# A change to a kernel

A Trainium2 kernel in raw Bass for eight cores. Each change is traced through the code before it is run; then its result is given, and at the end why.

## The inputs

From the reference program:

~~~python
kernel_name = 'mk_seq_preln_d2_jaxref_1024_0c33b2'
~~~

The reference program's inputs, by name, type and shape, before any split over the cores:

~~~text
L0_attn_x: float32 [8, 2048, 1024]
L0_attn_Wqkv: float32 [3072, 1024]
L0_attn_bqkv: float32 [3072]
L0_attn_Wo: float32 [1024, 1024]
L0_attn_bo: float32 [1024]
L0_ffn_W1: float32 [4096, 1024]
L0_ffn_b1: float32 [4096]
L0_ffn_W2: float32 [1024, 4096]
L0_ffn_b2: float32 [1024]
L1_attn_Wq: float32 [1024, 256]
L1_attn_Wk: float32 [1024, 256]
L1_attn_Wv: float32 [1024, 1024]
L1_attn_Wo: float32 [1024, 1024]
L1_ffn_w_gate: int32 [3072, 1024]
L1_ffn_w_up: int32 [3072, 1024]
L1_ffn_w_down: int32 [1024, 3072]
~~~

## The kernel

This version passes the check below. Parts that the changes do not touch are left out, as marked.

~~~python
import itertools
import math
from contextlib import ExitStack
import numpy as np
import concourse.bass as bass
import concourse.mybir as mybir
from concourse.bass_utils import run_bass_kernel_spmd
F32 = mybir.dt.float32
BF16 = mybir.dt.bfloat16
I32 = mybir.dt.int32
AF = mybir.ActivationFunctionType
AL = mybir.AluOpType
AX = mybir.AxisListType
D = 1024
NFC = 8
FF = 4096
# ... lines 17 to 30 left out
def host_prepare(inputs):
# ... lines 32 to 43 left out
    H["wo0"] = _tile_km(np.asarray(inputs["L0_attn_Wo"], f32).T)
# ... lines 45 to 62 left out
def build_program(T=2048):
    NT = T // 512
    NTT = T // 128
# ... lines 66 to 69 left out
    NKT = T // 128
# ... lines 71 to 74 left out
    NB = 8 * NT
    nc = bass.Bass("TRN2", target_bir_lowering=False)
    st = ExitStack()
    dram = {"x": nc.dram_tensor("x", [128, NFC * T], F32, kind="ExternalInput").ap()}
    for nm, shp, dt in [
        ("wq0", [8, 128, 1024], F32), ("wk0", [8, 128, 1024], F32), ("wv0", [128, 8 * 1024], F32),
        ("bq0", [128, 8], F32), ("bk0", [128, 8], F32), ("bv0", [128, 8], F32),
        ("wo0", [128, 8 * 1024], F32), ("bo0", [128, 8], F32),
# ... lines 83 to 88 left out
    ]:
        dram[nm] = nc.dram_tensor(nm, shp, dt, kind="ExternalInput").ap()
    dram["out"] = nc.dram_tensor("out", [128, NFC * T], F32, kind="ExternalOutput").ap()
    dram["w1b"] = nc.dram_tensor("w1b", [NFC, 128, FF], BF16, kind="Internal").ap()
    dram["w2b"] = nc.dram_tensor("w2b", [NK0, 128, D], BF16, kind="Internal").ap()
    dram["den"] = nc.dram_tensor("den", [NB, 1024], F32, kind="Internal").ap()
    dram["rden"] = nc.dram_tensor("rden", [NB, 1024], F32, kind="Internal").ap()
    def sem(name):
        return st.enter_context(nc.semaphore(name))
    def sbuf(name, shp, dt, stk=st):
        return stk.enter_context(nc.sbuf_tensor(name, shp, dt))
# ... lines 100 to 103 left out
    ONES_F = sbuf("ONES_F", [128, 128], F32)
    ONES_M = sbuf("ONES_M", [128, 128], BF16)
    BLK = sbuf("BLK", [128, 128], BF16)
    TRIL = sbuf("TRIL", [128, 128], BF16)
    IDN = sbuf("IDN", [128, 128], BF16)
    IOTA = sbuf("IOTA", [128, 128], F32)
    BQ = sbuf("BQ", [128, 8], F32)
    BQ8 = sbuf("BQ8", [128, 8], F32)
    BK = sbuf("BK", [128, 8], F32)
    BV = sbuf("BV", [128, 8], BF16)
    BO = sbuf("BO", [128, 8], F32)
    BO2 = sbuf("BO2", [128, 8], F32)
    B1 = sbuf("B1", [128, NK0], F32)
    B2 = sbuf("B2", [128, 8], F32)
# ... lines 118 to 124 stand in the diff
    RS1 = sbuf("RS1", [128, 1], F32)
    THRV = sbuf("THRV", [128, 2], F32)
    X = sbuf("X", [128, NFC * T], F32)
    place = [nc.sbuf_base - 4 * NFC * T]
    def at(name, cols, dt, off=None):
        o = place[0] if off is None else off
        t = nc.alloc_sbuf_tensor_at(name, [128, cols], dt, offset=o)
        if off is None:
            place[0] = o + cols * (2 if dt is BF16 else 4)
        return t
    V0 = at("V0", NTT * 8 * 192, BF16)
    QP = [at(f"QP{i}", T, BF16) for i in range(2)]
    KP = [at(f"KP{i}", T, BF16) for i in range(2)]
    assert place[0] == nc.sbuf_base
    o_y = place[0]
    Y = at("Y0", NFC * T, BF16)
# ... lines 141 to 148 stand in the diff
    WTB = [at(f"WTB{i}", 1024, BF16) for i in range(4)]
    QS = at("QS", T, BF16)
    KS = at("KS", T, BF16)
    WQP = [at(f"WQP{i}", 1024, BF16) for i in range(2)]
    WKP = [at(f"WKP{i}", 1024, BF16) for i in range(2)]
    o_wv = place[0]
    WV = [at(f"WV{i}", 8 * 512, BF16) for i in range(2)]
    WO0 = at("WO0", 8 * 1024, BF16, o_wv)
    XB = [at(f"XB{i}", NFC * 512, BF16, o_y + i * 2 * NFC * 512) for i in range(NT)]
    XSQ = [at(f"XSQ{i}", NFC * 512, BF16, o_w + i * 2 * NFC * 512) for i in range(2)]
    MB = [at(f"MB{i}", 512, BF16, o_p + i * 6144) for i in range(2)]
    RR = [at(f"RR{i}", 512, BF16, o_p + i * 6144 + 1024) for i in range(2)]
    UU = [at(f"UU{i}", 512, F32, o_p + i * 6144 + 2048) for i in range(2)]
    WW = [at(f"WW{i}", 512, F32, o_p + i * 6144 + 4096) for i in range(2)]
    v5 = V0.rearrange("p (t r g d) -> p t r g d", t=NTT, r=8, g=3)
    def xs(c, tc):
        return X[:, c * T + tc * 512: c * T + tc * 512 + 512]
# ... lines 166 to 169 left out
    d_x = [sem(f"d_x{i}") for i in range(NT)]
# ... lines 171 to 176 left out
    l_w = sem("l_w")
    l_r = sem("l_r")
    l_app = sem("l_app")
    ak_mm = sem("ak_mm")
    ak_ev = sem("ak_ev")
    av_mm = sem("av_mm")
    av_ev = sem("av_ev")
    n_sq = sem("n_sq")
    an_mm = sem("an_mm")
# ... lines 186 to 199 stand in the diff
    def load_v(e, hf):
        e.dma_start(WV[hf].rearrange("p (c f) -> p c f", f=512),
                    dram["wv0"].rearrange("p (c f) -> p c f", f=1024)[:, :, hf * 512:(hf + 1) * 512]
                    ).then_inc(d_wv[hf], 16)
    with ExitStack() as ps:
        PM = [psum(f"PM{i}", [128, 512], F32, ps) for i in range(2)]
        PE2 = [psum(f"PE2{i}", [128, 512], F32, ps) for i in range(2)]
        PKQ = psum("PKQ", [128, 1024], F32, ps)
        PV0 = psum("PV0", [128, 1024], F32, ps)
        def start_pool(e):
            xv = dram["x"].rearrange("p (c t) -> p c t", c=NFC)
            def load_x(tc):
                e.dma_start(XB[tc].rearrange("p (c t) -> p c t", c=NFC),
# ... lines 213 to 223 stand in the diff
                   allow_small_or_imprecise_dtypes=True)
            e.dma_start(BV[:, :], dram["bv0"]).then_inc(d_bv, 16)
        def start_sp(e):
            e.dma_start(BQ[:, :], dram["bq0"]).then_inc(d_b, 16)
            e.dma_start(BK[:, :], dram["bk0"]).then_inc(d_b, 16)
            e.dma_start(BO[:, :], dram["bo0"]).then_inc(d_b, 16)
            e.dma_start(B1[:, :], dram["b1"]).then_inc(d_b, 16)
            e.dma_start(B2[:, :], dram["b2"]).then_inc(d_b, 16)
        def start_pe(e):
            def stats(tc):
                e.wait_ge(d_x[tc], 16)
# ... lines 235 to 247 left out
            for tc in range(NT):
# ... lines 249 to 253 left out
                for w, WB in enumerate((WKP[0], WQP[0])):
                    if tc > 0:
                        e.wait_ge(ak_ev, 2 * tc - 1 + w)
                    for c in range(NFC):
                        i = e.matmul(PKQ[:, w * 512:(w + 1) * 512], WB[:, c * 128:(c + 1) * 128],
                                     x0s(c, tc * 512, 512), start=(c == 0), stop=(c == NFC - 1))
                    i.then_inc(ak_mm, 1)
                if tc == 0:
                    e.wait_ge(d_wv[0], 16)
                for tt in range(4 * tc, 4 * tc + 4):
                    if tt >= 2:
                        e.wait_ge(av_ev, tt - 1)
                    for c in range(NFC):
                        i = e.matmul(PV0[:, (tt % 2) * 512:(tt % 2) * 512 + 512],
                                     x0s(c, tt * 128, 128), WV[0][:, c * 512:(c + 1) * 512],
# ... lines 269 to 290 stand in the diff
                    e.wait_ge(av_mm, tt + 1)
                    e.activation(ev_v(tt, 0),
                                 PV0[:, (tt % 2) * 512:(tt % 2) * 512 + 512].rearrange(
                                     "p (r g d) -> p r g d", r=4, g=2),
                                 AF.Copy).then_inc(av_ev, 1)
            for tc in range(NT):
                b = tc % 2
                e.wait_ge(l_st, tc + 1)
                if tc >= 2:
                    e.wait_ge(l_app, tc - 1)
                e.activation(MB[b][:, :], PM[b][:, :], AF.Copy)
                e.activation(UU[b][:, :], PM[b][:, :], AF.Square).then_inc(l_u, 1)
                e.wait_ge(l_w, tc + 1)
                e.activation(WW[b][:, :], WW[b][:, :], AF.Ln, bias=CB[:, 0:1])
                e.drain()
                e.activation(RR[b][:, :], WW[b][:, :], AF.Exp, scale=-0.5).then_inc(l_r, 1)
                if tc > 0:
# ... lines 308 to 316 stand in the diff
            e.memset(ONES_M[:, :], 1.0 / 1024.0)
            e.memset(BLK[:, :], 0.0)
            e.drain()
            e.memset(BLK[0:64, 0:64], 1.0)
# ... lines 321 to 327 stand in the diff
                    e.wait_ge(l_st, tc - 1)
                e.tensor_mul(XSQ[tc % 2][:, :], XB[tc][:, :], XB[tc][:, :]).then_inc(l_sq, 1)
            def keys(tc):
                if tc == 0:
                    e.wait_ge(d_b, 16 * 5)
                    e.tensor_scalar_mul(BQ8[:, :], BQ[:, :], 0.125)
                    e.drain()
                e.wait_ge(ak_mm, 2 * tc + 1)
                ev_k(e, KP[0][:, tc * 512:(tc + 1) * 512], PKQ[:, 0:512], 0).then_inc(ak_ev, 1)
                e.wait_ge(ak_mm, 2 * tc + 2)
                ev_q(e, QP[0][:, tc * 512:(tc + 1) * 512], PKQ[:, 512:1024], 0).then_inc(ak_ev, 1)
            square(0)
            for tc in range(NT):
# ... lines 341 to 343 left out
                if tc + 1 < NT:
                    square(tc + 1)
                e.wait_ge(l_u, tc + 1)
                e.tensor_sub(WW[b][:, :], PE2[b][:, :], UU[b][:, :]).then_inc(l_w, 1)
                e.tensor_sub(xl, xb, MB[b][:, :].unsqueeze(1).broadcast_to([128, NFC, 512]))
                e.drain()
                e.wait_ge(l_r, tc + 1)
                e.tensor_mul(xl, xl, RR[b][:, :].unsqueeze(1).broadcast_to([128, NFC, 512])
                             ).then_inc(l_app, 1)
# ... lines 353 to 376 stand in the diff
            blk.tensor(start_pe)
            blk.scalar(start_act)
            blk.vector(start_dve)
    d_sl = [sem(f"d_sl{i}") for i in range(3)]
    d_st = [sem(f"d_st{i}") for i in range(4)]
    d_dn = sem("d_dn")
    d_dt = sem("d_dt")
    d_rs = sem("d_rs")
    d_rb = sem("d_rb")
    d_wo0 = sem("d_wo0")
    d_xr = [sem(f"d_xr{i}") for i in range(NT)]
    s_s = sem("s_s")
    s_exp = sem("s_exp")
    s_pv = sem("s_pv")
    af_mm = sem("af_mm")
    f_ev = sem("f_ev")
    po_ev = sem("po_ev")
    s_rc = sem("s_rc")
    s_nrm = sem("s_nrm")
    t_sum = sem("t_sum")
    t_tot = sem("t_tot")
    t_cmp = sem("t_cmp")
    o_mm = sem("o_mm")
    o_ev = sem("o_ev")
    NSTEP = NB * NKT
    FILL = []
    nv = 0
    for b in range(NB):
        pr, qc = divmod(b, NT)
# ... lines 406 to 424 stand in the diff
        S = psum("S", [128, 2048], F32, ps)
        G = [psum("G0", [128, 1024], F32, ps), psum("G1", [128, 1024], F32, ps)]
        w1q = dram["w1"].rearrange("c p (q f) -> c q p f", f=1024)
        w1bq = dram["w1b"].rearrange("c p (q f) -> c q p f", f=1024)
        def slab(w, s):
            return w1q[s // 4, s % 4] if w == 0 else dram["w2"][s]
        def slab_b(w, s):
            return w1bq[s // 4, s % 4] if w == 0 else dram["w2b"][s]
        def attn_pe(e):
            def scores(i):
                b, kt = divmod(i, NKT)
                pr, qc = divmod(b, NT)
# ... lines 437 to 443 stand in the diff
                                 QP[pr % 2][64 * aa:64 * aa + 64, qc * 512:(qc + 1) * 512],
                                 start=True, stop=True)
                m.then_inc(s_s, 1)
            def values(i):
                b, kt = divmod(i, NKT)
                pr = b // NT
                e.wait_ge(s_exp, i + 1)
                if kt == 0:
                    if b >= 2:
                        e.wait_ge(po_ev, b - 1)
                    if b >= 1:
                        e.wait_ge(f_ev, FBASE[b])
                for aa in range(2):
                    v0 = kt * 8 * 192 + pr * 192 + 64 * aa
                    m = e.matmul(G[b % 2][:, aa * 512:(aa + 1) * 512], V0[:, v0:v0 + 128],
                                 P[i % 4][:, aa * 512:(aa + 1) * 512],
                                 start=(kt == 0), stop=(kt == NKT - 1))
                m.then_inc(s_pv, 1)
            def fill(b):
                nx = b // NT + 1
                pool = G[(b + 1) % 2]
                if b > 0:
# ... lines 466 to 476 stand in the diff
                        WB = WKP[nx % 2] if kind == "K" else WQP[nx % 2]
                        if kind == "K" and a == 0:
                            e.wait_ge(d_wqk[nx % 2], 32 * (nx // 2 + 1))
                        for c in range(NFC):
                            m = e.matmul(px, WB[:, c * 128:(c + 1) * 128],
                                         x0s(c, a * 512, 512), start=(c == 0), stop=(c == NFC - 1))
                            if c < NFC - 1:
                                yield
                        m.then_inc(af_mm, 1)
                    elif kind == "V":
                        if a == 0:
                            e.wait_ge(d_wv[1], 16)
                        for c in range(NFC):
                            m = e.matmul(px, x0s(c, a * 128, 128), WV[1][:, c * 512:(c + 1) * 512],
                                         start=(c == 0), stop=(c == NFC - 1))
                            if c < NFC - 1:
                                yield
                        m.then_inc(af_mm, 1)
# ... lines 495 to 523 stand in the diff
                                    yield
                        m.then_inc(af_mm, 1)
                    yield
            scores(0)
            scores(1)
            for b in range(NB):
                pieces = fill(b) if FILL[b] else iter(())
                total = sum(SIZE[k] for k, _ in FILL[b])
                done = 0
                for kt in range(NKT):
                    i = b * NKT + kt
                    if i + 2 < NSTEP:
                        scores(i + 2)
                    values(i)
                    want = min(total, max(total * (kt - 2) // 12, kt - 2)) if kt < 14 else total
                    while done < want:
                        next(pieces)
                        done += 1
                for _ in pieces:
                    pass
            for g in range(NFC * NT):
                tc, fc = divmod(g, NFC)
                if fc == 0:
                    e.wait_ge(s_nrm, NB - NT + tc + 1)
                if g >= 4:
                    e.wait_ge(o_ev, g - 3)
                elif g == 0:
                    e.wait_ge(s_exp, NSTEP)
                for c in range(NFC):
                    m = e.matmul(S[:, (g % 4) * 512:(g % 4) * 512 + 512],
                                 WO0[:, c * 1024 + fc * 128: c * 1024 + fc * 128 + 128],
                                 Y[:, c * T + tc * 512: c * T + tc * 512 + 512],
                                 start=(c == 0), stop=(c == NFC - 1))
                m.then_inc(o_mm, 1)
        def attn_act(e):
            for i in range(NSTEP):
                b, kt = divmod(i, NKT)
                pr, qc = divmod(b, NT)
# ... lines 562 to 577 stand in the diff
                    for s in range(32):
                        n = w * 64 + s
                        e.wait_ge(d_sl[n % 3], 16 * (n // 3 + 1))
                        e.reduce_sum(RACC[:, s:s + 1], WSL[n % 3][:, :], axis=AX.X,
                                     apply_absolute_value=True).then_inc(t_sum, 1)
                        if s == 31:
                            e.drain()
                            e.reduce_sum(RS1[:, 0:1], RACC[:, 0:32], axis=AX.X)
                            e.drain().then_inc(t_tot, 1)
                        yield
                    for s in range(32):
                        n = w * 64 + 32 + s
                        m = w * 32 + s
                        e.wait_ge(d_sl[n % 3], 16 * (n // 3 + 1))
# ... lines 592 to 597 stand in the diff
                        e.drain().then_inc(t_cmp, 1)
                        yield
# ... lines 600 to 606 stand in the diff
            def normalize(b):
# ... lines 608 to 616 stand in the diff
                nx = b // NT + 1
                pool = G[(b + 1) % 2]
                px = pool[:, (j % 2) * 512:(j % 2) * 512 + 512]
                e.wait_ge(af_mm, FBASE[b] + j + 1)
                if kind == "K":
                    ev_k(e, KP[nx % 2][:, a * 512:(a + 1) * 512], px, nx).then_inc(f_ev, 1)
                    if a == NT - 1:
                        e.drain()
                        e.tensor_mul(KS[:, :], KP[nx % 2][:, :], KP[nx % 2][:, :]).then_inc(n_sq, 1)
                elif kind == "Q":
                    ev_q(e, QP[nx % 2][:, a * 512:(a + 1) * 512], px, nx).then_inc(f_ev, 1)
                    if a == NT - 1:
                        e.drain()
                        e.tensor_mul(QS[:, :], QP[nx % 2][:, :], QP[nx % 2][:, :]).then_inc(n_sq, 1)
                elif kind == "V":
# ... lines 632 to 652 stand in the diff
                    e.drain()
# ... lines 654 to 685 stand in the diff
                tc, fc = divmod(g, NFC)
                e.wait_ge(o_mm, g + 1)
                if fc == 0:
                    e.wait_ge(d_xr[tc], 16)
                e.scalar_tensor_tensor(xs(fc, tc), S[:, (g % 4) * 512:(g % 4) * 512 + 512],
                                       BO2[:, fc:fc + 1], xs(fc, tc), AL.add, AL.add
                                       ).then_inc(o_ev, 1)
        def attn_pool(e):
            e.tensor_single_scalar(TRIL[:, :], IOTA[:, :], 0.0, AL.is_ge)
            e.tensor_single_scalar(IDN[:, :], IOTA[:, :], 0.0, AL.is_equal)
            e.tensor_single_scalar(HMASK[:, :], IOTA16[:, :], 0.0, AL.is_le)
            e.tensor_single_scalar(IOTA16[:, :], IOTA16[:, :], -16.0, AL.is_gt)
            e.drain()
            e.tensor_mul(HMASK[:, :], HMASK[:, :], IOTA16[:, :])
            def load_slab(n):
                w, r = divmod(n, 64)
                e.dma_start(WSL[n % 3][:, :], slab(w, r % 32)).then_inc(d_sl[n % 3], 16)
# ... lines 703 to 715 stand in the diff
                else:
                    m = w * 32 + r - 32
                    e.wait_ge(t_cmp, m + 1)
# ... lines 719 to 735 stand in the diff
                e.dma_start(DT[:, :], dram["den"][b].rearrange("(p f) -> p f", f=8)
                            ).then_inc(d_dt, 16)
                e.wait_ge(s_rc, b + 1)
# ... lines 739 to 749 stand in the diff
            blk.scalar(attn_act)
            blk.vector(attn_dve)
            blk.gpsimd(attn_pool)
            blk.sync(attn_sp)
    ln_cast = sem("ln_cast")
    ln_sq = sem("ln_sq")
    ln_sA = sem("ln_sA")
    ln_sB = sem("ln_sB")
# ... lines 758 to 763 left out
    def ln_phase(XLN, which):
        k0 = which * NT
        with ExitStack() as ps:
# ... lines 767 to 772 left out
            RB = sbuf("lnRB" + sfx, [128, 512], BF16, ps)
# ... lines 774 to 802 left out
            def act(e):
                for tc in range(NT):
# ... lines 805 to 807 left out
                    for c in range(NFC):
                        i = e.activation(blk8(XB, c), xs(c, tc), AF.Copy)
                    i.then_inc(ln_cast, 1)
                    e.wait_ge(ln_mom, k + 1)
                    e.activation(lnwS, wS, AF.Ln, scale=2.0 ** -20, bias=CB[0:1, 0:1])
                    e.drain()
                    e.activation(rS, lnwS, AF.Exp, scale=-0.5).then_inc(ln_rs, 1)
                    e.wait_ge(ln_bc, k + 1)
                    e.activation(RB[:, :], psR[:, :], AF.Copy)
                    e.activation(MRB[:, :], psM[:, :], AF.Copy).then_inc(ln_bev, 1)
            def dve(e):
                for tc in range(NT):
# ... lines 820 to 828 left out
                    e.drain()
                    e.tensor_mul(uS, sS, sS)
                    e.drain()
# ... lines 832 to 836 left out
                    e.drain()
                    e.tensor_copy(RBF[:, 512:1024], mrS).then_inc(ln_row, 1)
                    e.wait_ge(ln_bev, k + 1)
                    for c in range(NFC):
                        e.tensor_mul(blk8(TMPA, c), blk8(XB, c), RB[:, :])
                    e.drain()
# ... lines 843 to 850 left out
    def proj_phase(which, W, bias, d_w, loads):
# ... lines 852 to 855 left out
        with ExitStack() as ps:
            PWO = psum(f"PWO{which}", [128, 1024], F32, ps)
            T1 = sbuf(f"T1{which}", [128, 1024], F32, ps)
            def pe(e):
                e.wait_ge(d_w, loads)
                for g in range(NG):
                    fc, tc = divmod(g, NT)
                    if g >= 2:
                        e.wait_ge(w_ev, g - 1)
                    for c in range(NFC):
                        i = e.matmul(PWO[:, (g % 2) * 512:(g % 2) * 512 + 512],
                                     W[:, c * 1024 + fc * 128: c * 1024 + fc * 128 + 128],
                                     Y[:, c * T + tc * 512: c * T + tc * 512 + 512],
                                     start=(c == 0), stop=(c == NFC - 1))
                    i.then_inc(w_mm, 1)
            def act(e):
                for g in range(NG):
                    fc, tc = divmod(g, NT)
# ... lines 874 to 878 left out
                    if bias is None:
                        e.activation(t1, pw, AF.Copy).then_inc(w_ev, 1)
                    else:
                        e.activation(t1, pw, AF.Identity, bias=bias[:, fc:fc + 1]).then_inc(w_ev, 1)
            def dve(e):
                for g in range(NG):
                    fc, tc = divmod(g, NT)
                    e.wait_ge(w_ev, g + 1)
                    e.tensor_add(xs(fc, tc), xs(fc, tc),
                                 T1[:, (g % 2) * 512:(g % 2) * 512 + 512]).then_inc(w_add, 1)
            def pool(e):
                if which == 0:
                    e.dma_start(W[:, :], dram["wo0"]).then_inc(d_w, 16)
# ... lines 892 to 907 left out
    with ExitStack() as ps:
# ... lines 909 to 913 left out
        w1v = dram["w1b"].rearrange("c p (b f) -> b c p f", f=512)
        w2v = dram["w2b"].rearrange("k p (b f) -> b k p f", f=128)
# ... lines 916 to 950 left out
        def ffn0_act(e):
            for tch in range(NTCH):
                for g in range(NG1):
                    fidx, col = divmod(g, NCOL)
# ... lines 955 to 967 left out
        def ffn0_dve(e):
            for tch in range(NTCH):
                for g in range(NG2):
                    dcc, col = divmod(g, NCOL)
# ... lines 972 to 1020 left out
    with ExitStack() as ps:
# ... lines 1022 to 1026 left out
        NQ = 4 * NT
        def qkv1_pe(e):
            e.wait_ge(d_qkv1, 48)
            for g in range(NQ):
                which, r = divmod(g, 2 * NT)
                fc, tc = divmod(r, NT)
# ... lines 1033 to 1035 left out
                for c in range(NFC):
                    i = e.matmul(PP1[:, (g % 2) * 512:(g % 2) * 512 + 512],
                                 WB[:, c * 256 + fc * 128: c * 256 + fc * 128 + 128],
# ... lines 1039 to 1041 left out
            e.wait_ge(q_ev, NQ)
            for g in range(2 * NTT):
                which, tt = divmod(g, NTT)
# ... lines 1045 to 1054 left out
            for g in range(2 * NTT):
                tt, half = divmod(g, 2)
# ... lines 1057 to 1064 left out
        def qkv1_act(e):
            for g in range(NQ):
                which, r = divmod(g, 2 * NT)
                fc, tc = divmod(r, NT)
                e.wait_ge(q_mm, g + 1)
                e.activation((QF, KF)[which][:, fc * T + tc * 512: fc * T + tc * 512 + 512],
                             PP1[:, (g % 2) * 512:(g % 2) * 512 + 512], AF.Copy).then_inc(q_ev, 1)
            for g in range(2 * NTT):
                which, tt = divmod(g, NTT)
                e.wait_ge(k_mm, g + 1)
                e.activation((QTK, KTK)[which][:, tt * 256:(tt + 1) * 256],
                             PP1[:, (g % 2) * 512:(g % 2) * 512 + 256], AF.Identity,
                             scale=(S1 if which == 0 else S1 / math.sqrt(2.0))).then_inc(k_ev, 1)
        def qkv1_dve(e):
            v4 = V1.rearrange("p (t h f) -> p t h f", t=NTT, h=16)
            e.memset(v4[:, :, :, 64:65], 1.0)
            e.drain().then_inc(v_ones, 1)
            for g in range(2 * NTT):
                tt, half = divmod(g, 2)
# ... lines 1084 to 1088 left out
        def qkv1_pool(e):
            e.dma_start(WQ1[:, :], dram["wq1"]).then_inc(d_qkv1, 16)
            e.dma_start(WK1[:, :], dram["wk1"]).then_inc(d_qkv1, 16)
            e.dma_start(WV1[:, :], dram["wv1"]).then_inc(d_qkv1, 16)
# ... lines 1093 to 1115 left out
    Y = sbuf("Y1", [128, NFC * T], BF16, es1y)
    WO1 = sbuf("WO1b", [128, 8 * 1024], BF16, es1y)
    with ExitStack() as ps:
        KFB = [[sbuf(f"KFB{i}_{j}", [128, 2 * 384], BF16, ps) for j in range(2)] for i in range(2)]
# ... lines 1120 to 1134 left out
        def unit(i):
            hp, r = divmod(i, 2 * NCH)
            ch, lane = divmod(r, 2)
# ... lines 1138 to 1204 left out
        def lin_act(e):
            def y_out(i):
# ... lines 1207 to 1210 left out
                e.activation(YT1[lane][:, :], PY[lane][0:64, :], AF.Copy).then_inc(u_yt, 1)
            for i in range(NU):
                h, ch, lane = unit(i)
                if i + 1 < NU and unit(i + 1)[1] > 0:
# ... lines 1215 to 1219 left out
                    e.activation(STSB[jl][:, :], PST[jl][:, :], AF.Copy).then_inc(u_sev, 1)
# ... lines 1221 to 1223 left out
                e.activation(ARAW[lane][:, :], PG[lane][:, :], AF.Square, scale=0.125,
                             bias=CB[:, 2:3]).then_inc(u_sq, 1)
                if i + 2 < NU and unit(i + 2)[1] > 0:
# ... lines 1227 to 1230 left out
                    e.activation(QFM[j % 3].rearrange("p (c t f) -> p t c f", c=3, t=2),
                                 PTR.rearrange("p (t c f) -> p t c f", t=2, c=3),
                                 AF.Copy).then_inc(u_qfm, 1)
# ... lines 1234 to 1236 left out
                e.activation(ZSC1[lane][64:65, :], PY[lane][64:65, :], AF.Ln)
                e.drain()
                e.activation(Z1[lane][64:65, :], ZSC1[lane][64:65, :], AF.Exp,
                             scale=-1.0).then_inc(u_z, 1)
# ... lines 1241 to 1243 left out
        def lin_dve(e):
# ... lines 1245 to 1252 left out
            e.drain().then_inc(u_init, 1)
            def build(i):
# ... lines 1255 to 1270 left out
                e.drain().then_inc(u_bld, 1)
# ... lines 1272 to 1284 left out
            def y_out(i):
# ... lines 1286 to 1288 left out
                y0 = (h // 2) * T + ch * 256
                e.tensor_mul(Y[64 * (h % 2): 64 * (h % 2) + 64, y0:y0 + 256],
# ... lines 1291 to 1311 left out
        def lin_pool(e):
            e.dma_start(WO1[:, :], dram["wo1"]).then_inc(d_wo1, 16)
# ... lines 1314 to 1333 left out
    with ExitStack() as ps:
# ... lines 1335 to 1382 left out
        def ffn1_act(e):
            for tch in range(NTCH):
                for gg in range(NG1):
# ... lines 1386 to 1389 left out
                    e.activation(SGT[:, :], PGU[:, (g % 2) * 512:(g % 2) * 512 + 512], AF.Sigmoid,
                                 scale=Q127).then_inc(g_sig, 1)
                for gg in range(NG2):
# ... lines 1393 to 1396 left out
                    e.activation(TF2[:, (n % 2) * 512:(n % 2) * 512 + 512],
                                 PDN[:, (n % 2) * 512:(n % 2) * 512 + 512], AF.Identity,
                                 scale=Q127 ** 3).then_inc(n_ev, 1)
        def ffn1_dve(e):
            for tch in range(NTCH):
                for gg in range(NG1):
                    g = NG1 * tch + gg
                    fidx, col = divmod(gg, NCOL)
# ... lines 1405 to 1407 left out
                    e.drain()
# ... lines 1409 to 1412 left out
                for gg in range(NG2):
                    n = NG2 * tch + gg
                    dcc, col = divmod(gg, NCOL)
# ... lines 1416 to 1418 left out
        def ffn1_pool(e):
            def load_gu(n):
                e.dma_start(WGS[n % 2].rearrange("p (c f) -> p c f", f=512),
                            dram["wg1"][n % NFB1].rearrange("c p f -> p c f")).then_inc(d_gu[n % 2], 16)
                e.dma_start(WUS[n % 2].rearrange("p (c f) -> p c f", f=512),
                            dram["wu1"][n % NFB1].rearrange("c p f -> p c f")).then_inc(d_gu[n % 2], 16)
            def load_d(n):
                e.dma_start(WDS[n % 2].rearrange("p (k f) -> p k f", f=128),
                            dram["wd1"][n % NFC].rearrange("k p f -> p k f")).then_inc(d_wd[n % 2], 16)
# ... lines 1428 to 1446 left out
    def out_sp(e):
        e.dma_start(dram["out"], X[:, :]).then_inc(d_out, 16)
# ... lines 1449 to 1455 left out
def kernel(**inputs):
    T = 2048
# ... lines 1458 to 1461 left out
    for c in range(8):
        m = dict(H)
        m["x"] = host_x_core(x[c], T)
        in_maps.append(m)
# ... lines 1466 to 1468 left out
~~~

## The check

Each version is built for the chip and then run in the instruction-level simulator with its race detector on. The run must end, and the outputs must be finite and agree with the reference within bounds. A version can fail by a data race, a semaphore race, a deadlock, NaN or inf, wrong values, a read of memory that it has not written, or a refusal by the build. The simulator fills memory that was never written with NaN and refuses most reads of bytes that still belong to an earlier tile. The race detector takes semaphore waits and drains, with what follows from them, as order. Queue order serves between TensorE's matmuls and transposes, except in the row-tile case below; on another engine it does not order a compute instruction's write after an earlier compute instruction's read, whatever the distance. It also counts as data races, when nothing orders them, two engines on one PSUM bank and 32-partition quadrant, reads included; two matmuls from different row tiles of one tiling mode into one bank and quadrant; and two Pool instructions in which different Q7 cores both read or both write the same 16 partitions, the cores being counted from each operand's start partition. A wait on an engine's compute instruction covers its earlier compute instructions. Most reads of SBUF or PSUM bytes last written under another tensor's name are refused, padding included.

## Change 1, to the kernel above

~~~diff
--- before.py
+++ after.py
@@ -118,7 +118,8 @@
     CB = sbuf("CB", [128, 3], F32)
     HMASK = sbuf("HMASK", [128, 8], F32)
     IOTA16 = sbuf("IOTA16", [128, 8], F32)
-    NRED = sbuf("NRED", [128, 8], F32)
+    NRED = sbuf("NRED", [128, 12], F32)
+    MX2 = sbuf("MX2", [128, 2], F32)
     NEGC = [sbuf(f"NEGC{i}", [128, 1], F32) for i in range(2)]
     DT = sbuf("DT", [128, 8], F32)
     RACC = sbuf("RACC", [128, 32], F32)
@@ -141,8 +142,8 @@
     XLN0 = at("XLN0", NFC * T, BF16)
     o_p = place[0]
     P = [at(f"P{i}", 1024, BF16) for i in range(4)]
-    TU = at("TU", 1024, F32)
-    RB = at("RB", 512, F32)
+    TU = [at(f"TU{i}", 1024, F32) for i in range(2)]
+    RB = [at(f"RB{i}", 512, F32) for i in range(2)]
     o_w = place[0]
     WSL = [at(f"WSL{i}", 1024, F32) for i in range(3)]
     TMP = at("TMP", 1024, BF16)
@@ -186,14 +187,20 @@
     an_ev = sem("an_ev")
     ag_mm = sem("ag_mm")
     g_mx = sem("g_mx")
-    g_ex = sem("g_ex")
-    g_neg = sem("g_neg")
     def ev_q(e, dst, px, pr):
         return e.tensor_scalar(dst, px, 0.125, BQ8[:, pr:pr + 1], AL.mult, AL.add)
     def ev_k(e, dst, px, pr):
         return e.tensor_scalar_add(dst, px, BK[:, pr:pr + 1])
     def ev_v(tt, hf):
         return v5[:, tt, 4 * hf:4 * hf + 4, 0:3:2, :]
+    def bound(e):
+        e.drain()
+        e.reduce_max(NRED[:, 8:9], NRED[:, 0:4], axis=AX.X)
+        e.reduce_max(NRED[:, 9:10], NRED[:, 4:8], axis=AX.X)
+        e.drain()
+        e.tensor_mul(MX2[0:1, 0:1], NRED[0:1, 8:9], NRED[0:1, 9:10])
+        e.tensor_mul(MX2[64:65, 1:2], NRED[64:65, 8:9], NRED[64:65, 9:10])
+        e.drain().then_inc(g_mx, 1)
     def load_pair(e, pr):
         e.dma_start(WKP[pr % 2][:, :], dram["wk0"][pr]).then_inc(d_wqk[pr % 2], 16)
         e.dma_start(WQP[pr % 2][:, :], dram["wq0"][pr]).then_inc(d_wqk[pr % 2], 16)
@@ -213,11 +220,15 @@
                             xv[:, :, tc * 512:(tc + 1) * 512]).then_inc(d_x[tc], 16)
             load_x(0)
             load_pair(e, 0)
+            e.wait_ge(d_x[0], 16)
+            load_x(1)
             load_v(e, 0)
-            for tc in range(1, NT):
-                load_x(tc)
+            e.wait_ge(d_x[1], 16)
+            load_x(2)
+            load_x(3)
+            e.wait_ge(d_x[3], 16)
+            load_pair(e, 1)
             load_v(e, 1)
-            load_pair(e, 1)
             e.iota(IOTA[:, :], [[1, 128]], channel_multiplier=-1,
                    allow_small_or_imprecise_dtypes=True)
             e.iota(IOTA16[:, :], [[16, 8]], channel_multiplier=-1,
@@ -269,22 +280,16 @@
                                      start=(c == 0), stop=(c == NFC - 1))
                     i.then_inc(av_mm, 1)
             e.wait_ge(ak_ev, 2 * NT)
-            for j in range(4):
-                if j % 2 == 0:
-                    e.wait_ge(n_sq, j // 2 + 1)
-                if j > 0:
-                    e.wait_ge(an_ev, j)
-                for h in range(2):
-                    i = e.matmul(PKQ[:, h * 512:(h + 1) * 512], BLK[:, :],
-                                 (KS, QS)[j // 2][:, (j % 2) * 1024 + h * 512:
-                                                  (j % 2) * 1024 + h * 512 + 512],
-                                 start=True, stop=True)
-                i.then_inc(an_mm, 1)
+            for j in range(8):
+                if j % 4 == 0:
+                    e.wait_ge(n_sq, j // 4 + 1)
+                if j >= 2:
+                    e.wait_ge(an_ev, j - 1)
+                e.matmul(PKQ[:, (j % 2) * 512:(j % 2) * 512 + 512], BLK[:, :],
+                         (KS, QS)[j // 4][:, (j % 4) * 512:(j % 4) * 512 + 512],
+                         start=True, stop=True).then_inc(an_mm, 1)
             e.wait_ge(g_mx, 1)
-            for h in range(2):
-                i = e.matmul(PKQ[:, 512 * h:512 * h + 1], ONES_F[64 * h:64 * h + 1, :],
-                             NRED[64 * h:64 * h + 1, 6:7], start=True, stop=True)
-            i.then_inc(ag_mm, 1)
+            e.matmul(PKQ[:, 0:2], ONES_F[:, :], MX2[:, :], start=True, stop=True).then_inc(ag_mm, 1)
         def start_act(e):
             def values(tc):
                 for tt in range(4 * tc, 4 * tc + 4):
@@ -308,9 +313,12 @@
                     values(tc - 1)
             values(NT - 1)
             e.wait_ge(g_mx, 2)
-            e.activation(NRED[:, 7:8], NRED[:, 7:8], AF.Ln)
+            e.activation(NRED[:, 10:11], NRED[:, 10:11], AF.Ln)
             e.drain()
-            e.activation(NEGC[0][:, :], NRED[:, 7:8], AF.Exp, scale=0.5).then_inc(g_ex, 1)
+            e.activation(NRED[:, 11:12], NRED[:, 10:11], AF.Exp, scale=0.5)
+            e.drain()
+            e.activation(NEGC[0][:, :], NRED[:, 11:12], AF.Copy, scale=-1.0)
+            e.drain()
         def start_dve(e):
             e.memset(ONES_B[:, :], 1.0)
             e.memset(ONES_F[:, :], 1.0)
@@ -321,7 +329,9 @@
             e.memset(BLK[64:128, 64:128], 1.0)
             e.memset(CB[:, 0:1], 1e-5)
             e.memset(CB[:, 2:3], 0.5)
+            e.memset(MX2[:, :], 0.0)
             e.drain().then_inc(c_one, 1)
+            e.memset(v5[:, :, :, 1, :], 1.0)
             def square(tc):
                 e.wait_ge(d_x[tc], 16)
                 if tc >= 2:
@@ -353,24 +363,17 @@
                 if tc > 0:
                     keys(tc - 1)
             keys(NT - 1)
-            e.memset(v5[:, :, :, 1, :], 1.0)
             e.drain()
             e.tensor_mul(KS[:, :], KP[0][:, :], KP[0][:, :]).then_inc(n_sq, 1)
             e.tensor_mul(QS[:, :], QP[0][:, :], QP[0][:, :]).then_inc(n_sq, 1)
-            for j in range(4):
+            for j in range(8):
                 e.wait_ge(an_mm, j + 1)
-                e.reduce_max(NRED[:, j:j + 1], PKQ[:, :], axis=AX.X).then_inc(an_ev, 1)
-            e.drain()
-            e.reduce_max(NRED[:, 4:5], NRED[:, 0:2], axis=AX.X)
-            e.reduce_max(NRED[:, 5:6], NRED[:, 2:4], axis=AX.X)
-            e.drain()
-            e.tensor_mul(NRED[:, 6:7], NRED[:, 4:5], NRED[:, 5:6])
+                e.reduce_max(NRED[:, j:j + 1], PKQ[:, (j % 2) * 512:(j % 2) * 512 + 512],
+                             axis=AX.X).then_inc(an_ev, 1)
+            bound(e)
+            e.wait_ge(ag_mm, 1)
+            e.reduce_max(NRED[:, 10:11], PKQ[:, 0:2], axis=AX.X)
             e.drain().then_inc(g_mx, 1)
-            e.wait_ge(ag_mm, 1)
-            e.reduce_max(NRED[:, 7:8], PKQ.rearrange("p (h f) -> p h f", h=2)[:, :, 0], axis=AX.X)
-            e.drain().then_inc(g_mx, 1)
-            e.wait_ge(g_ex, 1)
-            e.tensor_scalar_mul(NEGC[0][:, :], NEGC[0][:, :], -1.0).then_inc(g_neg, 1)
         with nc.Block() as blk:
             blk.gpsimd(start_pool)
             blk.sync(start_sp)
@@ -406,19 +409,24 @@
         row = []
         if pr < 7:
             row = [[("K", 0), ("K", 1), ("K", 2)], [("K", 3), ("Q", 0), ("Q", 1)],
-                   [("Q", 2), ("Q", 3), ("NK", 0), ("NK", 1)],
-                   [("NQ", 0), ("NQ", 1), ("GB", 0)]][qc]
-        if b in (8, 24):
+                   [("NK", 0), ("Q", 2), ("NK", 1), ("Q", 3), ("NK", 2), ("NK", 3)],
+                   [("NQ", 0), ("NQ", 1), ("NQ", 2), ("NQ", 3), ("GB", 0)]][qc]
+        if b in (6, 22):
             row = [("T", b // 16)] + row
         if pr < 4:
-            for _ in range((0, 0, 1, 3)[qc]):
-                row = row + [("V", nv)]
+            for at_end in ((), (), (-1,), (2, 4, 7))[qc]:
+                row.insert(at_end if at_end > 0 else len(row), ("V", nv))
                 nv += 1
         if b == 28:
             row = [("B", 0)]
         FILL.append(row)
     FBASE = [sum(len(r) for r in FILL[:b]) for b in range(NB + 1)]
-    SIZE = {"K": 8, "Q": 8, "V": 8, "NK": 2, "NQ": 2, "GB": 2, "T": 1, "B": 64}
+    PIECES = [(6, 6, 6, 6, 6, 2, 7, 6, 6, 7, 6, 6, 7, 6, 6, 7)[b % 16] for b in range(NB)]
+    SLABS = []
+    for b in range(NB):
+        steps = sum(PIECES[b - b % 16:b])
+        SLABS.append(64 * (b // 16) + min(steps, 32) + max(0, steps - 32) // 2)
+    SIZE = {"K": 8, "Q": 8, "V": 8, "NK": 1, "NQ": 1, "GB": 1, "T": 1, "B": 64}
     def fills_of(pair):
         return FBASE[NT * pair]
     with ExitStack() as ps:
@@ -437,7 +445,7 @@
                 if i >= 2:
                     e.wait_ge(s_exp, i - 1)
                 if qc == 0 and kt == 0 and pr > 0:
-                    e.wait_ge(f_ev, FBASE[b - 2] + 2)
+                    e.wait_ge(f_ev, FBASE[b - 2] + 4)
                 for aa in range(2):
                     m = e.matmul(S[:, (i % 2) * 1024 + aa * 512: (i % 2) * 1024 + aa * 512 + 512],
                                  KP[pr % 2][64 * aa:64 * aa + 64, kt * 128:(kt + 1) * 128],
@@ -466,11 +474,7 @@
                     e.wait_ge(po_ev, b)
                 for j, (kind, a) in enumerate(FILL[b]):
                     n = FBASE[b] + j
-                    wide = kind in ("NK", "NQ", "GB", "T", "B")
-                    after = j > 0 and FILL[b][j - 1][0] in ("NK", "NQ", "GB", "T", "B")
-                    if j > 0 and (wide or after):
-                        e.wait_ge(f_ev, n)
-                    elif j > 1:
+                    if j > 1:
                         e.wait_ge(f_ev, n - 1)
                     px = pool[:, (j % 2) * 512:(j % 2) * 512 + 512]
                     if kind in ("K", "Q"):
@@ -495,29 +499,22 @@
                     elif kind in ("NK", "NQ"):
                         SRC = KS if kind == "NK" else QS
                         e.wait_ge(n_sq, 2 * nx + (1 if kind == "NK" else 2))
-                        e.matmul(pool[:, 0:512], BLK[:, :], SRC[:, a * 1024:a * 1024 + 512],
-                                 start=True, stop=True)
-                        yield
-                        e.matmul(pool[:, 512:1024], BLK[:, :],
-                                 SRC[:, a * 1024 + 512:a * 1024 + 1024],
+                        e.matmul(px, BLK[:, :], SRC[:, a * 512:(a + 1) * 512],
                                  start=True, stop=True).then_inc(af_mm, 1)
                     elif kind == "GB":
                         e.wait_ge(g_mx, 2 * nx + 1)
-                        e.matmul(pool[:, 0:1], ONES_F[0:1, :], NRED[0:1, 6:7],
-                                 start=True, stop=True)
-                        yield
-                        e.matmul(pool[:, 512:513], ONES_F[64:65, :], NRED[64:65, 6:7],
+                        e.matmul(px[:, 0:2], ONES_F[:, :], MX2[:, :],
                                  start=True, stop=True).then_inc(af_mm, 1)
                     elif kind == "T":
                         e.wait_ge(t_tot, a + 1)
-                        e.matmul(pool[:, 0:1], ONES_F[:, :], RS1[:, :],
+                        e.matmul(px[:, 0:1], ONES_F[:, :], RS1[:, :],
                                  start=True, stop=True).then_inc(af_mm, 1)
                     else:
                         e.wait_ge(d_wo0, 16)
                         e.wait_ge(d_bv, 16)
                         for fc in range(NFC):
                             for c in range(NFC):
-                                m = e.matmul(pool[:, fc:fc + 1],
+                                m = e.matmul(px[:, fc:fc + 1],
                                              WO0[:, c * 1024 + fc * 128: c * 1024 + fc * 128 + 128],
                                              BV[:, c:c + 1], start=(c == 0), stop=(c == NFC - 1))
                                 if fc + c < 2 * NFC - 2:
@@ -562,16 +559,16 @@
                 e.wait_ge(s_s, i + 1)
                 if i >= 4:
                     e.wait_ge(s_pv, i - 3)
-                if qc == 0 and kt == 0:
-                    e.wait_ge(g_neg, pr + 1)
                 e.activation(P[i % 4][:, :], S[:, (i % 2) * 1024:(i % 2) * 1024 + 1024], AF.Exp,
                              bias=NEGC[pr % 2][:, 0:1]).then_inc(s_exp, 1)
                 if qc == NT - 1 and kt == NKT - 4 and pr < 7:
                     e.wait_ge(g_mx, 2 * (pr + 2))
-                    e.activation(NRED[:, 7:8], NRED[:, 7:8], AF.Ln)
+                    e.activation(NRED[:, 10:11], NRED[:, 10:11], AF.Ln)
                     e.drain()
-                    e.activation(NEGC[(pr + 1) % 2][:, :], NRED[:, 7:8], AF.Exp,
-                                 scale=0.5).then_inc(g_ex, 1)
+                    e.activation(NRED[:, 11:12], NRED[:, 10:11], AF.Exp, scale=0.5)
+                    e.drain()
+                    e.activation(NEGC[(pr + 1) % 2][:, :], NRED[:, 11:12], AF.Copy, scale=-1.0)
+                    e.drain()
         def attn_dve(e):
             def ternary():
                 for w in range(2):
@@ -592,6 +589,7 @@
                         if m >= 4:
                             e.wait_ge(d_st[m % 4], 16 * (m // 4))
                         e.tensor_single_scalar(TMP[:, :], WSL[n % 3][:, :], THRV[:, 1:2], AL.is_lt)
+                        yield
                         e.drain()
                         e.scalar_tensor_tensor(WTB[m % 4][:, :], WSL[n % 3][:, :], THRV[:, 0:1],
                                                TMP[:, :], AL.is_gt, AL.subtract)
@@ -600,7 +598,7 @@
             tern = ternary()
             def take_out(b):
                 e.wait_ge(s_pv, (b + 1) * NKT)
-                e.tensor_copy(TU[:, :], G[b % 2][:, :]).then_inc(po_ev, 1)
+                e.tensor_copy(TU[b % 2][:, :], G[b % 2][:, :]).then_inc(po_ev, 1)
             def reciprocals(b):
                 e.wait_ge(d_dt, 16 * (b + 1))
                 e.reciprocal(DT[:, :], DT[:, :]).then_inc(s_rc, 1)
@@ -608,9 +606,9 @@
                 pr, qc = divmod(b, NT)
                 y0 = pr * T + qc * 512
                 e.wait_ge(d_rb, 32 * (b + 1))
-                e.tensor_mul(Y[0:64, y0:y0 + 512], TU[0:64, 0:512], RB[0:64, :])
-                e.tensor_mul(Y[64:128, y0:y0 + 512], TU[64:128, 512:1024],
-                             RB[64:128, :]).then_inc(s_nrm, 1)
+                e.tensor_mul(Y[0:64, y0:y0 + 512], TU[b % 2][0:64, 0:512], RB[b % 2][0:64, :])
+                e.tensor_mul(Y[64:128, y0:y0 + 512], TU[b % 2][64:128, 512:1024],
+                             RB[b % 2][64:128, :]).then_inc(s_nrm, 1)
                 e.drain()
             def take_fill(b, j):
                 kind, a = FILL[b][j]
@@ -632,21 +630,16 @@
                     e.tensor_copy(ev_v(a, 1), px.rearrange("p (r g d) -> p r g d", r=4, g=2)
                                   ).then_inc(f_ev, 1)
                 elif kind == "NK":
-                    e.reduce_max(NRED[:, a:a + 1], pool[:, :], axis=AX.X).then_inc(f_ev, 1)
+                    e.reduce_max(NRED[:, a:a + 1], px, axis=AX.X).then_inc(f_ev, 1)
                 elif kind == "NQ":
-                    e.reduce_max(NRED[:, 2 + a:3 + a], pool[:, :], axis=AX.X).then_inc(f_ev, 1)
-                    if a == 1:
-                        e.drain()
-                        e.reduce_max(NRED[:, 4:5], NRED[:, 0:2], axis=AX.X)
-                        e.reduce_max(NRED[:, 5:6], NRED[:, 2:4], axis=AX.X)
-                        e.drain()
-                        e.tensor_mul(NRED[:, 6:7], NRED[:, 4:5], NRED[:, 5:6])
-                        e.drain().then_inc(g_mx, 1)
+                    e.reduce_max(NRED[:, 4 + a:5 + a], px, axis=AX.X).then_inc(f_ev, 1)
+                    if a == 3:
+                        bound(e)
                 elif kind == "GB":
-                    e.reduce_max(NRED[:, 7:8], pool[:, 0:2], axis=AX.X).then_inc(f_ev, 1)
+                    e.reduce_max(NRED[:, 10:11], px[:, 0:2], axis=AX.X).then_inc(f_ev, 1)
                     e.drain().then_inc(g_mx, 1)
                 elif kind == "T":
-                    e.tensor_scalar(THRV[:, 0:1], pool[:, 0:1], 1.0 / (32 * 128.0 * 1024.0), 1e-8,
+                    e.tensor_scalar(THRV[:, 0:1], px[:, 0:1], 1.0 / (32 * 128.0 * 1024.0), 1e-8,
                                     AL.mult, AL.max).then_inc(f_ev, 1)
                     e.drain()
                     e.tensor_scalar_mul(THRV[:, 0:1], THRV[:, 0:1], 0.5)
@@ -654,32 +647,29 @@
                     e.tensor_scalar_mul(THRV[:, 1:2], THRV[:, 0:1], -1.0)
                     e.drain()
                 else:
-                    e.tensor_add(BO2[:, :], pool[:, 0:8], BO[:, :]).then_inc(f_ev, 1)
+                    e.tensor_add(BO2[:, :], px[:, 0:8], BO[:, :]).then_inc(f_ev, 1)
                     e.drain()
             for b in range(NB):
-                pr, qc = divmod(b, NT)
                 nf = len(FILL[b])
                 if b > 0:
                     take_out(b - 1)
-                pieces = 4
-                for j in range(max(nf, 2)):
+                pieces = PIECES[b]
+                for j in range(max(nf, 3)):
                     if j < nf:
                         take_fill(b, j)
-                    if pieces > 0:
+                    if j == 0 and b > 1:
+                        normalize(b - 2)
+                    elif j == 1 and b > 0:
+                        reciprocals(b - 1)
+                    if pieces > 0 and (j < nf - 1 or nf < 3):
                         next(tern, None)
                         pieces -= 1
-                    if j == 1 and b > 0:
-                        reciprocals(b - 1)
-                while pieces > 0:
+                for _ in range(pieces):
                     next(tern, None)
-                    pieces -= 1
-                if b > 0:
-                    normalize(b - 1)
-                if qc == NT - 1 and pr < 7:
-                    e.wait_ge(g_ex, pr + 2)
-                    e.tensor_scalar_mul(NEGC[(pr + 1) % 2][:, :], NEGC[(pr + 1) % 2][:, :],
-                                        -1.0).then_inc(g_neg, 1)
+            for _ in tern:
+                pass
             take_out(NB - 1)
+            normalize(NB - 2)
             reciprocals(NB - 1)
             normalize(NB - 1)
             for g in range(NFC * NT):
@@ -703,13 +693,12 @@
             for n in range(3):
                 load_slab(n)
             for n in range(128):
-                if n % 16 == 0:
-                    pr = n // 16
-                    if 1 <= pr < 7:
+                for pr in range(1, 7):
+                    if n == SLABS[NT * pr]:
                         e.wait_ge(af_mm, fills_of(pr))
                         load_pair(e, pr + 1)
-                    if pr == 4:
-                        e.dma_start(WO0[:, :], dram["wo0"]).then_inc(d_wo0, 16)
+                        if pr == 4:
+                            e.dma_start(WO0[:, :], dram["wo0"]).then_inc(d_wo0, 16)
                 w, r = divmod(n, 64)
                 if r < 32:
                     e.wait_ge(t_sum, w * 32 + r + 1)
@@ -719,17 +708,19 @@
                     e.dma_start(slab_b(w, m % 32), WTB[m % 4][:, :]).then_inc(d_st[m % 4], 16)
                 if n + 3 < 128:
                     load_slab(n + 3)
+            for tc in range(NT):
+                if tc == 0:
+                    e.wait_ge(s_pv, NSTEP)
+                elif tc == 1:
+                    e.wait_ge(d_rb, 32 * NB)
+                e.dma_start(X.rearrange("p (c t) -> p c t", c=NFC)[:, :, tc * 512:(tc + 1) * 512],
+                            dram["x"].rearrange("p (c t) -> p c t", c=NFC)[
+                                :, :, tc * 512:(tc + 1) * 512]).then_inc(d_xr[tc], 16)
         def attn_sp(e):
             for b in range(NB):
                 e.wait_ge(po_ev, b + 1)
-                e.dma_start(dram["den"][b:b + 1, 0:512], TU[64:65, 0:512]).then_inc(d_dn, 16)
-                e.dma_start(dram["den"][b:b + 1, 512:1024], TU[0:1, 512:1024]).then_inc(d_dn, 16)
-                if b == NB - 1:
-                    for tc in range(NT):
-                        e.dma_start(
-                            X.rearrange("p (c t) -> p c t", c=NFC)[:, :, tc * 512:(tc + 1) * 512],
-                            dram["x"].rearrange("p (c t) -> p c t", c=NFC)[
-                                :, :, tc * 512:(tc + 1) * 512]).then_inc(d_xr[tc], 16)
+                e.dma_start(dram["den"][b:b + 1, 0:512], TU[b % 2][64:65, 0:512]).then_inc(d_dn, 16)
+                e.dma_start(dram["den"][b:b + 1, 512:1024], TU[b % 2][0:1, 512:1024]).then_inc(d_dn, 16)
                 e.wait_ge(d_dn, 32 * (b + 1))
                 if b > 0:
                     e.wait_ge(s_rc, b)
@@ -739,11 +730,11 @@
                 e.dma_start(dram["rden"][b].rearrange("(p f) -> p f", f=8), DT[:, :]
                             ).then_inc(d_rs, 16)
                 e.wait_ge(d_rs, 16 * (b + 1))
-                if b > 0:
-                    e.wait_ge(s_nrm, b)
-                e.dma_start(RB[0:64, :], dram["rden"][b, 0:512].partition_broadcast(64)
+                if b > 1:
+                    e.wait_ge(s_nrm, b - 1)
+                e.dma_start(RB[b % 2][0:64, :], dram["rden"][b, 0:512].partition_broadcast(64)
                             ).then_inc(d_rb, 16)
-                e.dma_start(RB[64:128, :], dram["rden"][b, 512:1024].partition_broadcast(64)
+                e.dma_start(RB[b % 2][64:128, :], dram["rden"][b, 512:1024].partition_broadcast(64)
                             ).then_inc(d_rb, 16)
         with nc.Block() as blk:
             blk.tensor(attn_pe)
~~~

### Trace

1. Hunks in order.
   - NRED goes from 8 to 12 columns; MX2 [128,2] is new.
   - TU and RB become pairs, moving everything from o_w up by 6144 bytes.
   - g_ex and g_neg go; `bound` is added.
   - start_pool paces its loads with d_x waits.
   - Start norms: eight matmuls over the two PKQ banks, then one MX2 matmul. ACT negates NEGC itself.
   - The V0 ones memset moves earlier.
   - FILL, PIECES, SLABS and SIZE change, as does the scores wait.
   - Fill kinds use px, one bank each.
   - The ternary generator gets an extra yield; normalize lags by one more block.
   - Slab and pair loads follow SLABS; the X reload moves to Pool.
   - SP uses TU[b%2] and RB[b%2].

2. Space. V0 49152 + QP 8192 + KP 8192 = 65536, so the assert on place[0] still holds. Above the base: Y 32768, XLN0 32768, P 8192, TU 8192, RB 4096, WSL 12288, TMP 2048, WTB 8192, QS and KS 8192, WQP and WKP 8192, WV 16384. That is 141312. With X it is 206848. The Trainium skill gives about 208 KiB usable, which leaves about 6,000. The named constants are ONES_F 512, ONES_M, BLK, TRIL and IDN 1024 together, IOTA 512, and the small ones about 700. ONES_B adds about 256 if it is shaped like ONES_M. The total is near 3 KiB, so it fits; lines 100 to 103 are left out. Overlays: MB to WW take 12288 bytes from o_p, inside P and TU0; XSQ takes 16384 from o_w, inside WSL, TMP and WTB, as before.

3. MX2. Is every row written before the 128-row matmul? `e.memset(MX2[:, :], 0.0)` and a drain come first. `bound` then writes [0,0] and [64,1], drains and raises g_mx. The products read NRED at partition 0 and at partition 64, so each op has both inputs in one quadrant. The ones matmul gives both head bounds on all partitions, and reduce_max over two columns takes the larger. In later pairs DVE rewrites MX2 only after waiting on af_mm for later fills, which covers the earlier GB read.

4. Start norms. j=0,1 follow ak_ev 8. j=2 waits an_ev 1, which frees bank 0; j=7 waits 6, which frees bank 1. The final matmul waits g_mx 1, after all eight reductions. PE and DVE never share a bank.

5. ACT chain without g_ex. Ln into column 10, drain, Exp into 11, drain, Copy with scale -1 into NEGC, drain. The Trainium skill gives func(scale*in+bias), so the result is negative as before. Is NEGC overwritten while an older Exp reads it? Two drains precede the write. Can DVE overwrite column 10 before ACT finished? The next GB reduce waits on af_mm from a PE instruction placed after PE waits on later s_exp values, and those cover ACT's chain. Ordered.

6. Fill rows. qc=3, pr<4: start [NQ0,NQ1,NQ2,NQ3,GB]; inserts at 2, 4 and 7 give NQ0,NQ1,V,NQ2,V,NQ3,GB,V, 29 pieces. ACT stops after step kt=12 for GB. PE can finish values(12) and its fill there, while scores at kt=13 would need exp 13. So GB has to be issued by kt=12: want = max(29*10//12, 10) = 24, and GB is piece 21. For pr≥4 the total is 5 and want is 5. For b=6 (29 pieces) there is no ACT wait. Each NK, NQ, GB and T yields once, matching SIZE 1. No cycle.

7. Half reuse. Piece j writes half j%2 and waits `f_ev, n - 1`, meaning piece j-2 is evacuated. j=0,1 rest on po_ev b. values(b,0) waits f_ev FBASE[b], so all fills left that G. Closed.

8. Scores wait at a new pair: `FBASE[b - 2] + 4`. For b=8 row 6 is T,NK0,Q2,NK1,Q3,..., so +4 misses Q3. Is Q3 read too early? The scores of b=8 are issued at b=7, kt=14, after values(7,0) waited f_ev FBASE[7], which includes Q3 of block 6. The same holds at b=24. The short count is harmless.

9. Ternary counts. PIECES 0..5 sum to 32, so t_tot is raised before take_fill(6,0). Blocks 6..15 sum to 64, that is two steps for each of 32 slabs. The second half starts at 16 and reaches 32 at the end of 21, before T in block 22. The new yield sits before `e.drain()`, so TMP is still drained before it is read, and no other code writes TMP.

10. Pool. SLABS at b=4,8,12,16,20,24 are 24,38,51,64,88,102. At n=24 Pool has needed t_sum 24, done in blocks 0..3, and waits af_mm FBASE[4]. Slabs to 26 are loaded by then, and DVE needs only 0..23 in those blocks. At n=38: 13 steps give six compares and half the next; n=37 needed t_cmp 6, and slab 38 is already loaded (up to 40). n=51 needs 19 compares, and 38 steps give 19. n=64 needs 32, done. n=88 needs t_sum 56, done. n=102 needs t_cmp 38, done. Pair loads overwrite buffers whose matmuls af_mm covers, and K waits 32*(nx//2+1). WO0 overlays WV at FBASE[16], after the last V in block 15.

11. TU and RB. take_out(b) writes TU[b%2] after normalize(b-2) and its drain; that normalize waited on d_rb, which follows SP's d_dn wait, so the DMA reads are done too. RB[b%2] is loaded after `s_nrm, b - 1`, which is normalize(b-2). Can d_rb mix blocks? SP's loads for b need reciprocals(b), which DVE issues after waiting for d_rb of b-1. j=1 always exists through max(nf,3). The tail runs take_out(31), normalize(30), reciprocals(31), normalize(31). The read of TU after take_out is ordered through po_ev, SP and d_rb.

12. X reload. It covers V0, QP and KP. `e.wait_ge(s_pv, NSTEP)` covers all scores and values on PE, and through f_ev and n_sq the DVE writes and squares. The d_rb 1024 wait needs reciprocals(31), which DVE runs before it waits on d_xr. No cycle. Pool's last slab needs t_cmp 64, given by the 192 pieces.

13. Start loads only wait on their own d_x. The ones memset writes group 1 while ACT writes groups 0 and 2, so the bytes are disjoint, and the later DVE drains and the block end cover it.

14. Weighing. No fault was found. The riskiest new access is the X reload over V0, closed by `e.wait_ge(s_pv, NSTEP)`; the riskiest wait is ACT's for GB, closed by want 24 against piece 21. What stays open is the left-out lines and the roughly 3 KiB space margin. The forecast is a pass.

Verdict before the run: it passes the check (chance of passing: 86 in 100).

### Result

The version passed the check. It also gave the right result on a Trainium2 chip.

## Why change 1 passed

A near version deadlocked:

~~~text
DeadlockException: Deadlock detected!
simulate(): machine quiescent with 5 timeline(s) still parked — deadlock:
  Core 0: DVE waits for PL, PL waits for PE, PE waits for DVE.
  Core 0: DVE is stuck at I-6608 (EventSemaphore, just before kernel.py:573): d_sl1 (Sem128) is 96 and must be >= 112. PL I-7772 (DMACopy, kernel.py:687) would add 16, but comes 4 instructions after I-7768, where PL is stuck; 36 more instructions would add to it.
[cut]
~~~

From that version to this one:

~~~diff
--- before.py
+++ after.py
@@ -412,5 +412,5 @@
                    [("NK", 0), ("Q", 2), ("NK", 1), ("Q", 3), ("NK", 2), ("NK", 3)],
                    [("NQ", 0), ("NQ", 1), ("NQ", 2), ("NQ", 3), ("GB", 0)]][qc]
-        if b in (8, 24):
+        if b in (6, 22):
             row = [("T", b // 16)] + row
         if pr < 4:
@@ -422,4 +422,9 @@
         FILL.append(row)
     FBASE = [sum(len(r) for r in FILL[:b]) for b in range(NB + 1)]
+    PIECES = [(6, 6, 6, 6, 6, 2, 7, 6, 6, 7, 6, 6, 7, 6, 6, 7)[b % 16] for b in range(NB)]
+    SLABS = []
+    for b in range(NB):
+        steps = sum(PIECES[b - b % 16:b])
+        SLABS.append(64 * (b // 16) + min(steps, 32) + max(0, steps - 32) // 2)
     SIZE = {"K": 8, "Q": 8, "V": 8, "NK": 1, "NQ": 1, "GB": 1, "T": 1, "B": 64}
     def fills_of(pair):
@@ -649,5 +654,5 @@
                 if b > 0:
                     take_out(b - 1)
-                pieces = 6
+                pieces = PIECES[b]
                 for j in range(max(nf, 3)):
                     if j < nf:
@@ -689,11 +694,10 @@
                 load_slab(n)
             for n in range(128):
-                if n % 16 == 0:
-                    pr = n // 16
-                    if 1 <= pr < 7:
+                for pr in range(1, 7):
+                    if n == SLABS[NT * pr]:
                         e.wait_ge(af_mm, fills_of(pr))
                         load_pair(e, pr + 1)
-                    if pr == 4:
-                        e.dma_start(WO0[:, :], dram["wo0"]).then_inc(d_wo0, 16)
+                        if pr == 4:
+                            e.dma_start(WO0[:, :], dram["wo0"]).then_inc(d_wo0, 16)
                 w, r = divmod(n, 64)
                 if r < 32:
~~~

The pass holds most narrowly where Pool paces the slab loads. At `if n == SLABS[NT * pr]` Pool stops on `e.wait_ge(af_mm, fills_of(pr))`, which needs every fill of the previous four blocks, while DVE runs ternary steps between those fills. For pr 1, `SLABS[4]` is 6+6+6+6 = 24. Slabs 0 to 26 are issued by then, and DVE needs only 0 to 23 before block 3's fills end.

The near version stopped at `n % 16 == 0`. At n = 16 only slabs up to 18 are issued, but six pieces per block put slab 19 in block 3. The message fits exactly: `d_sl1` at 96 counts slabs 1, 4, 7, 10, 13 and 16, and 112 is slab 19. Its load comes 4 instructions after the stuck one: two pair DMAs, the `t_sum` wait, then the load. Pool waits for PE's block 3 fills, PE for DVE's evacuations, and DVE for slab 19.

The rule comes from the code and the message: a load that DVE needs before the fills finish must not sit behind Pool's wait for those fills.

By the code, the near version would also reach compares in block 5 while T, which first writes THRV, came in block 8 (not run). `PIECES` sums to 32 over blocks 0 to 5, and T now opens block 6.

The trace in hindsight. The forecast was right, and step 10 decided it: it set `SLABS` of 24, 38, 51, 64, 88 and 102 against the steps DVE takes, and all recount. Step 9 closed the THRV order with 32 steps before T in block 6, and 64 more by block 15. Step 6's 24 against GB as piece 21 also recounts. Step 14 named the X reload and ACT's GB wait as riskiest; the near run shows slab pacing was at least as delicate, though step 10 had closed it. Step 2's 206848 bytes are right, but its roughly 3 KiB of constants rested partly on left-out lines; the successful build settles that space doubt.

To carry over. When a DMA queue waits for fills before issuing further loads, and the engine draining those fills consumes such loads in between, count for each wait point the loads already issued against the highest one needed before the fills end, and recount when pieces per block change.
